# A change to a kernel

A Trainium2 kernel in Tile. Each change is traced through the code before it is run; then its result is given, and at the end why.

## The inputs

The reference program's inputs, by name, type and shape:

~~~text
x: float32 [4, 16, 16, 1024]
L0_conv_Wq: float32 [1024, 1024]
L0_conv_Wk: float32 [1024, 256]
L0_conv_Wv: float32 [1024, 256]
L0_conv_q_gamma: float32 [1024]
L0_conv_q_beta: float32 [1024]
L0_conv_q_mean: float32 [1024]
L0_conv_q_var: float32 [1024]
L0_conv_v_gamma: float32 [256]
L0_conv_v_beta: float32 [256]
L0_conv_v_mean: float32 [256]
L0_conv_v_var: float32 [256]
L0_conv_rel_pos_emb: float32 [31, 31, 256, 1]
L1_attn_W_attn: float32 [3072, 1024]
L1_attn_b_attn: float32 [3072]
L1_attn_W_proj: float32 [1024, 1024]
L1_attn_b_proj: float32 [1024]
L1_ffn_gate_w: float32 [1024, 8]
L1_ffn_gate_b: float32 [8]
L1_ffn_expert_w: float32 [8, 1024, 1024]
L1_ffn_expert_b: float32 [8, 1024]
~~~

## The kernel

This version passes the check below. Parts that the changes do not touch are left out, as marked.

~~~python
from contextlib import ExitStack
import concourse.bass as bass
import concourse.tile as tile
from concourse import mybir
from concourse.bass import ts
from concourse.masks import make_causal_mask, make_identity, make_upper_triangular
from concourse._compat import with_exitstack
F32 = mybir.dt.float32
I32 = mybir.dt.int32
AF = mybir.ActivationFunctionType
ALU = mybir.AluOpType
AX = mybir.AxisListType
PSUM = bass.MemoryType.PSUM
P = 128
C = 1024
NC = C // P
B = 4
M = 256
TOK = B * M
NT = TOK // P
HEADS0 = 4
BH = B * HEADS0
SIDE = 16
REL = 2 * SIDE - 1
BAND = 4
BANDS = ((3, 4), (2, 5), (1, 6), (0, 7))
GROUP = 32
H = 16
D = C // H
NPAIR = H // 2
E = 8
HALF = 512
BN_EPS = 0.001
EPS = 1e-5
NEG = -1e29
THRESHOLD = 0.1
Q = 4
LEFT = 96
SLOTS = 4 * P + LEFT
SHORT = (0, E - 1)
@with_exitstack
def kernel_body(
    ctx: ExitStack,
# ... lines 44 to 51 left out
    q_mean: bass.AP,
    q_var: bass.AP,
    v_gamma: bass.AP,
    v_beta: bass.AP,
    v_mean: bass.AP,
    v_var: bass.AP,
    embT: bass.AP,
    W_attnT: bass.AP,
    b_qk: bass.AP,
    b_v: bass.AP,
    W_projT: bass.AP,
    b_proj: bass.AP,
    gate_w: bass.AP,
    gate_b: bass.AP,
    expert_w: bass.AP,
    expert_b: bass.AP,
    out: bass.AP,
):
    nc = tc.nc
    def pool(stack, name, bufs=1, **kw):
# ... lines 72 to 78 stand in the diff
    def big_tile(n, name, shape=(NC, TOK)):
        return big[n].tile([P, *shape], F32, tag="big", name=name)
    def w_tile(name, *parts, home=None, queue=nc.sync):
        w = (home or wpool).tile([P, NC, HALF], F32, tag="w", name=name)
        at = 0
        for part in parts:
            n = part.shape[1]
            queue.dma_start(w[:, :, at : at + n], part.rearrange("(c p) n -> p c n", p=P))
            at += n
        return w
    def mm(name):
        return ps.tile([P, HALF], F32, tag="mm", name=name)
    def tr(name):
        return ps.tile([P, HALF], F32, tag="tr", name=name)
    def inverse_root(dst, var, eps):
        nc.vector.tensor_scalar(dst, var, eps, None, ALU.add)
        nc.scalar.activation(dst, dst, AF.Sqrt)
        nc.vector.reciprocal(dst, dst)
    ident = const.tile([P, P], F32, tag="ident", name="ident")
    make_identity(nc, ident)
    x_home = ExitStack()
    x_pool = pool(x_home, "x_pool", side="right")
    dram = ctx.enter_context(tc.tile_pool(name="dram", bufs=1, space=bass.MemoryType.DRAM))
    x_rows = dram.tile([TOK, C], F32, name="x_rows")
# ... lines 103 to 107 left out
    def normalised(row, of, mean, rstd):
        less = small.tile([P, 1], F32, tag="ln_less", name="ln_less")
        done = nc.vector.scalar_tensor_tensor(less, mean, -1.0, rstd, ALU.mult, ALU.mult)
        nc.scalar.activation(
            row.rearrange("p (f c i) -> p c f i", f=Q, c=NC),
            of.rearrange("p (c f i) -> p c f i", c=NC, f=Q),
            AF.Identity,
            bias=less,
            scale=rstd,
        )
        return done
    def quarters_of(rows, row):
        for f in range(Q):
            nc.sync.dma_start(row[ts(f, 32), :, :], rows[:, f, :].rearrange("(g j) c -> j g c", j=32))
# ... lines 122 to 127 left out
    def layer_norm(ln, t, on_pe=False):
        stats = small.tile([P, 2, 6], F32, tag="ln_stats", name=f"ln1_stats{t}")
        for j in range(2):
            nc.vector.bn_stats(stats[:, j, :], xs[t][:, ts(j, HALF)])
        mv = small.tile([P, 2], F32, tag="ln_mv", name=f"ln1_mv{t}")
        nc.vector.bn_aggr(mv, stats)
        rstd = small.tile([P, 1], F32, tag="ln_rstd", name=f"ln1_rstd{t}")
        inverse_root(rstd, mv[:, 1:2], EPS)
        if on_pe:
            less = small.tile([P, 1], F32, tag="ln_less", name=f"ln1_less{t}")
            nc.vector.scalar_tensor_tensor(less, mv[:, 0:1], -1.0, rstd, ALU.mult, ALU.mult)
            for j in range(2):
                nc.scalar.activation(ln[:, ts(j, HALF)], xs[t][:, ts(j, HALF)], AF.Identity, bias=less, scale=rstd)
            return
        normalised(ln, xs[t], mv[:, 0:1], rstd)
    def turn_by_rows(ln, t, quarters, turns):
        rows = turns.tile([P, Q, C // Q], F32, tag="rows", name=f"ln1_rows{t}")
        nc.sync.dma_start(rows.rearrange("n f c -> n (f c)"), ln)
        quarters_of(rows, quarters)
    def turn_on_pe(ln, banks):
        for j, pt in enumerate(banks):
            for c in range(4):
                nc.tensor.transpose(pt[:, ts(c, P)], ln[:, (4 * j + c) * P : (4 * j + c + 1) * P], ident)
    def turned_on_pe(dst, t, banks):
        for j, pt in enumerate(banks):
            nc.scalar.copy(dst[:, 4 * j : 4 * j + 4, ts(t, P)], pt.rearrange("p (c n) -> p c n", c=4))
    in_order, bp_home = ExitStack(), ExitStack()
    with ExitStack() as layer0:
# ... lines 156 to 163 left out
        for i, a in enumerate((v_gamma, v_beta, v_mean, v_var)):
# ... lines 165 to 168 left out
        with ExitStack() as projection:
# ... lines 170 to 174 left out
            first_root = small.tile([P, 1], F32, tag="first_root", name="first_root", bufs=1)
# ... lines 176 to 180 left out
            at = 0
            for band in (b for both in BANDS for b in both):
                rows = min(BAND, REL - BAND * band)
                nc.sync.dma_start(
                    emb[:, :, at : at + rows, :].rearrange("p c i j -> p c (i j)"),
                    embT[:, :, BAND * REL * band : (BAND * band + rows) * REL],
                )
                at += rows
            chunks = {}
            def group_means(c):
                stats = small.tile([P, B, 6], F32, tag="gn_stats", name=f"gn_stats{c}")
                mv = small.tile([P, B, 2], F32, tag="gn_mv", name=f"gn_mv{c}")
                for b in range(B):
                    nc.vector.bn_stats(stats[:, b, :], xn[:, c, ts(b, M)])
                    nc.vector.bn_aggr(mv[:, b, :], stats[:, b, :])
                pm = tr(f"gn_pm{c}")
                nc.tensor.matmul(pm[:, :B], average, mv[:, :, 0], start=True, stop=True)
                chunks[c] = mv, pm
            def group_spreads(c):
                mv, pm = chunks[c]
                mean = small.tile([P, B], F32, tag="gn_mean", name=f"gn_mean{c}")
                nc.vector.tensor_copy(mean, pm[:, :B])
                spread = small.tile([P, B], F32, tag="gn_spread", name=f"gn_spread{c}")
# ... lines 204 to 206 left out
                pv = tr(f"gn_pv{c}")
                nc.tensor.matmul(pv[:, :B], average, spread, start=True, stop=True)
                chunks[c] = mean, pv
            def group_norm(c):
                mean, pv = chunks[c]
                rstd = small.tile([P, B], F32, tag="gn_rstd", name=f"gn_rstd{c}")
                inverse_root(rstd, pv[:, :B], EPS)
                less = small.tile([P, B], F32, tag="gn_less", name=f"gn_less{c}")
                nc.vector.scalar_tensor_tensor(less, mean, -1.0, rstd, ALU.mult, ALU.mult)
                for b in range(B):
                    nc.scalar.activation(
                        xn[:, c, ts(b, M)],
                        xn[:, c, ts(b, M)],
                        AF.Identity,
                        bias=less[:, b : b + 1],
                        scale=rstd[:, b : b + 1],
# ... lines 223 to 233 left out
            def q_out(pq, kc, t, q_s=None):
                if q_s is None:
                    q_s = projw.tile([P, HALF], F32, tag="q_s", name=f"q_s{kc}_{t}", bufs=3)
                nc.vector.tensor_mul(q_s, pq, q_scale[:, ts(kc, HALF)])
                for hl in range(2):
                    rows = slice(hl * 64, hl * 64 + 64)
                    for kl in range(2):
                        (nc.gpsimd if kl == hl else nc.vector).tensor_add(
                            q0[kl * 64 : kl * 64 + 64, kc, :, :, 2 * t + hl].rearrange("p i j -> p (i j)"),
                            q_s[rows, ts(kl, M)],
                            q_shift[rows, kc * HALF + kl * M : kc * HALF + (kl + 1) * M],
                        )
            two = ps.tile([P, 2, HALF], F32, tag="sc", name="pq_two", bufs=1)
            early = [mm(f"pq0_{t}") for t in range(3)] + [two[:, 0, :], two[:, 1, :], tr("pq1_2")]
            def keep_warm(n):
                for _ in range(n):
                    nc.tensor.matmul(early[0][:, :P], average, average, start=True, stop=True)
            with tc.manual_schedule():
# ... lines 252 to 257 left out
                for c in range(NC):
                    for t, pq in enumerate(early):
# ... lines 260 to 262 left out
                        elif t == (3 if c == 0 else 2) and c + 1 < NC:
                            group_spreads(c + 1)
                            group_norm(c + 1)
                    if c == NC - 4:
                        nc.vector.tensor_scalar(var_q, var_q, BN_EPS, None, ALU.add)
                        nc.scalar.activation(var_q, var_q, AF.Sqrt)
                    elif NC - 4 < c < NC - 1:
                        n = c - (NC - 3)
                        nc.vector.reciprocal(var_q[:, ts(n, M)], var_q[:, ts(n, M)])
                nc.vector.reciprocal(var_q[:, HALF:], var_q[:, HALF:])
                batch_norms()
            for t, pq in enumerate(early):
                q_out(pq, t // 3, t % 3)
            for kc in range(2):
                pq = mm(f"pq{kc}_3")
# ... lines 278 to 292 left out
            for n in (1, 2, 3, 5, 4, 7, 6):
                for pair, ((a11, a12, a21, a22), (c11, c12, c21, c22), (s1, s2, s3, s4)) in enumerate(pairs):
# ... lines 295 to 316 left out
                    if n == 6:
                        q_out(c12, 1, 4 + 2 * pair, c12)
                        q_out(c21, 0, 5 + 2 * pair, c21)
                        q_out(c22, 1, 5 + 2 * pair, c22)
# ... lines 321 to 323 left out
                elif n == 3:
                    nc.vector.tensor_sub(b22, b22, b11)
                    nc.vector.tensor_sub(b21, b21, b22)
            w_kv = w_tile("w_kv", Wk, Wv)
            k_q = l0.tile([P, B, 2, M], F32, tag="k_q", name="k_q")
            for t in range(NT):
                b, kc = divmod(t, 2)
                pk = (tr if t % 2 else mm)(f"pk{t}")
                for c in range(NC):
                    for kl in range(2):
                        nc.tensor.matmul(
                            pk[kl * 64 : kl * 64 + 64, :M],
                            xn[:, c, ts(b, M)].rearrange("p (d r) -> p r d", r=4)[:, 2 * kc + kl, :],
                            w_kv[:, c, :M],
# ... lines 338 to 340 left out
                top = small.tile([P, 1], F32, tag="k_top", name=f"k_top{t}")
                nc.vector.tensor_reduce(top, pk[:, :M], AX.X, ALU.max, negate=True)
                k_e = projw.tile([P, M], F32, tag="k_e", name=f"k_e{t}")
                total = small.tile([P, 1], F32, tag="k_total", name=f"k_total{t}")
                nc.scalar.activation(k_e, pk[:, :M], AF.Exp, bias=top, accum_out=total)
                nc.vector.reciprocal(total, total)
                nc.vector.tensor_scalar(k_q[:, b, kc, :], k_e, total, None, ALU.mult)
        def content(b, ih):
            heads = slice(b * HEADS0, b * HEADS0 + HEADS0)
            for mh in range(2):
                pc = (tr if mh else mm)(f"pc{ih}_{b}_{mh}")
# ... lines 352 to 366 left out
        def bands(k, half, band, n, first, T):
            rows = min(BAND, REL - BAND * band)
            for i in range(n):
                ni = first + i
                start = SIDE - 1 - ni
                for mh in range(2):
                    lo = max(BAND * band - start, mh * S2)
                    hi = min(BAND * band + rows - start, mh * S2 + S2)
                    if lo < hi:
                        at = half * 64 + (lo + start - BAND * band) * SIDE
                        to = s0[(lo - mh * S2) * SIDE : (hi - mh * S2) * SIDE, mh, ni, :, :]
                        moves.append((k, ni, to, T[at : at + (hi - lo) * SIDE, i, :, :]))
# ... lines 379 to 383 left out
        for k, ((low, high), T) in enumerate(zip(BANDS, homes)):
# ... lines 385 to 391 left out
            for n0 in range(0, SIDE, group):
                pT = mm(f"pT{k}_{n0}")
                out_T = pT[:, : group * BH * n_i].rearrange("p (j i h) -> p j i h", j=group, h=BH)
                for g in range(group):
                    nj = n0 + g
                    at = SIDE - 1 - nj
                    rows = sum(both) // SIDE
                    window = tpool.tile([P, 2, rows, SIDE], F32, tag="window", name=f"window{k}_{nj}", bufs=6, padded_shape=[P, 2, S2, SIDE])
                    (nc.vector if k > 1 and nj % 2 else nc.gpsimd).tensor_copy(window, emb[:, :, S2 * k : S2 * k + rows, at : at + SIDE])
# ... lines 401 to 411 left out
            for half, band in enumerate((low, high)):
# ... lines 413 to 417 left out
        a11, a12, a21, a22 = (w_kv[:, 4 * j : 4 * j + 4, M + i * P : M + (i + 1) * P] for i in range(2) for j in range(2))
        b11, b12, b21, b22 = (xn[:, 4 * j : 4 * j + 4, ts(l, HALF)] for j in range(2) for l in range(2))
        c11, c12, c21, c22 = (v_T[:, i, ts(l, HALF)] for i in range(2) for l in range(2))
        s_w = tpool.tile([P, 3, NC // 2, P], F32, tag="s_w", name="s_w", bufs=1)
        s1, s2, s4 = (s_w[:, i, :, :] for i in range(3))
        sums_of_A(a11, a12, a21, a22, s1, s2, s4)
        def v_product(n, a, b):
            bank = (mm if n % 2 else tr)(f"pv_{n}")
# ... lines 426 to 429 left out
        nc.scalar.copy(c22, p1)
        nc.vector.tensor_copy(c21, p1)
        nc.vector.tensor_sub(b11, b12, b11)
        p2 = v_product(2, a12, b21)
        nc.vector.tensor_add(c11, p2, c22)
        nc.vector.tensor_sub(b12, b12, b22)
        p3 = v_product(3, s4, b22)
        nc.vector.tensor_add(c12, p3, c22)
# ... lines 438 to 440 left out
        nc.vector.tensor_add(c12, p5, c12)
        nc.vector.tensor_add(c22, p5, c22)
        p7 = v_product(7, a21, b12)
        nc.vector.tensor_add(c21, p7, c21)
        nc.vector.tensor_add(c22, p7, c22)
        p6 = v_product(6, s2, b22)
        for to in (c12, c21, c22):
            nc.vector.tensor_add(to, p6, to)
        p4 = v_product(4, a22, b21)
        nc.vector.tensor_add(c21, p4, c21)
        for j in range(2):
            for th in range(2):
                nc.scalar.activation(
# ... lines 454 to 456 left out
                    bias=vp[:, 1, j : j + 1],
                    scale=vp[:, 0, j : j + 1],
                )
        x_at = x_pool.tile([P, NT, C], F32, tag="x", name="x_at")
        xs = [x_at[:, t, :] for t in range(NT)]
        late = pool(x_home, "late", 2, side="right")
        tiles = [(b, nt) for nt in (1, 0) for b in range(B)]
        for b, nt in tiles:
            t = 2 * b + nt
            nc.gpsimd.dma_start(xs[t], x[ts(t, P), :])
        ln1 = big_tile(1, "ln1")
        turns = layer0.enter_context(tc.tile_pool(name="turns0", bufs=3, space=bass.MemoryType.DRAM))
        ln_rows = wpool.tile([P, 4, C], F32, tag="w", name="ln_rows")
# ... lines 470 to 472 left out
        def spread(i):
            b, nt = tiles[i]
            t = 2 * b + nt
            if i == 0:
                content(b, nt)
            if i + 1 < NT:
                content(*tiles[i + 1])
            for hp in range(2):
                py = mm(f"py{t}_{hp}")
                for hl in range(2):
                    bh = b * HEADS0 + 2 * hp + hl
                    for mh in range(2):
                        nc.tensor.matmul(
                            py[:, ts(hl, M)],
                            s0[:, mh, ts(nt, S2), :, bh].rearrange("p i j -> p (i j)"),
                            v_T[:, mh, ts(b, M)],
# ... lines 489 to 493 left out
        def turn_quarters(i):
            of, quarters = to_turn[i]
            turn(ln1[:, :, ts(of, P)], quarters)
        spare = [
            of[:, :C].rearrange("p (f c) -> p f c", f=Q)
            for of in (emb.rearrange("p c i j -> p (c i j)"), s_w.rearrange("p a c n -> p (a c n)"))
        ]
        in_order.enter_context(tc.manual_schedule())
        for i in range(NT - 1):
            t = spread(i)
            quarters = None
            if i < NT - 2:
                if i < NT - 4:
                    quarters = spare[i % 2]
                else:
                    quarters = late.tile([P, Q, C // Q], F32, tag="xg", name=f"ln1_quarters{t}")
            to_turn.append((t, quarters))
            layer_norm(ln_rows[:, i % 3, :], t, i >= NT - 2)
            if i >= 2:
                turn_quarters(i - 2)
            if i < NT - 2:
                turn_by_rows(ln_rows[:, i % 3, :], t, quarters, turns)
                if i == 3:
                    w_v = [w_tile("w_v0", W_attnT[:, 2 * C : 2 * C + HALF])]
                nc.gpsimd.tensor_add(xs[t], xs[t], bp)
                nc.gpsimd.dma_start(x_rows[ts(t, P), :], xs[t])
            else:
                nc.sync.dma_start(x_rows[ts(t, P), :], xs[t])
        t = spread(NT - 1)
        nc.sync.dma_start(x_rows[ts(t, P), :], xs[t])
        s_v = big_tile(0, "s_v", (2, 3, NC // 2, M))
# ... lines 525 to 531 stand in the diff
        v1 = [l1.tile([P, NT, M], F32, tag=f"v1_{g}", name=f"v1_{g}") for g in range(4)]
        b11, b12, b21, b22 = (ln1[:, 4 * j : 4 * j + 4, ts(l, HALF)] for j in range(2) for l in range(2))
        n_products = 0
        def product(name, stationary, moving, n, tag=None):
            nonlocal n_products
            n_products += 1
            bank = (tag or (mm if n_products % 2 else tr))(name)[:, :n]
            for c in range(NC // 2):
                nc.tensor.matmul(bank, stationary(c), moving(c), start=(c == 0), stop=(c == NC // 2 - 1))
            return bank
        def blocks_v(r):
            return [w_v[r][:, 4 * j : 4 * j + 4, ts(i, M)] for i in range(2) for j in range(2)]
        def one(r, t, n, tag=None):
            a11, a12, s3, a22 = blocks_v(r)
            s1, s2, s4 = (s_v[:, r, i, :, :] for i in range(3))
            a = (a11, a12, s4, a22, s1, s2, s3)[n - 1]
            b = {1: b11, 2: b21, 3: b22, 7: b12}[n] if n in (1, 2, 3, 7) else T[{4: 2, 5: 0, 6: 1}[n]]
            return product(f"pv{r}_{t}_{n}", lambda c: b[:, c, ts(t, P)], lambda c: a[:, c, :], M, tag)
        def homes(r, t):
            return [v1[2 * r + i][:, 4 * l + t, :] for i in range(2) for l in range(2)]
# ... lines 552 to 554 left out
        def second(r, t, bank):
            c11, c12, c21, c22 = homes(r, t)
            nc.vector.tensor_add(c11, bank, c22)
        def sums_of_B(some):
            def of(block):
                return block.rearrange("p c (u o n) -> p c u o n", o=2, n=P)[:, :, :, some, :]
            d11, d12, d21, d22, t0, t1, t2 = (of(block) for block in (b11, b12, b21, b22, *T))
# ... lines 562 to 567 left out
        def others_v(r, t):
            c11, c12, c21, c22 = homes(r, t)
            nc.vector.tensor_add(c22, one(r, t, 6), c22)
            nc.vector.tensor_add(c21, one(r, t, 7), c22)
            nc.vector.tensor_add(c12, c12, c22)
            p5 = one(r, t, 5)
            nc.vector.tensor_add(c12, p5, c12)
            nc.vector.tensor_add(c22, p5, c21)
            nc.vector.tensor_add(c21, one(r, t, 4), c21)
# ... lines 577 to 581 left out
        seconds = [first(0, 1, tr, tr), first(0, 3, mm, tr)]
        layer_norm(ln_rows[:, (NT - 1) % 3, :], t, True)
        two = ps.tile([P, 2, HALF], F32, tag="sc", name="ln_two", bufs=1)
# ... lines 585 to 587 left out
        turn_quarters(NT - 3)
        for done in seconds:
            second(*done)
        second(*first(0, 0, mm, mm))
        banks = tr("ln_pt0"), mm("ln_pt1")
        turn_on_pe(ln_rows[:, (NT - 1) % 3, :], banks)
        turned_on_pe(ln1, t, banks)
        second(*first(0, 2, tr, tr))
        x_home.close()
        sums = ExitStack()
        s_pool = pool(sums, "s_pool", 2, side="right")
        l1w = pool(attention, "l1w", 2)
        T = [s_pool.tile([P, NC // 2, HALF], F32, tag=f"T{i}", name=f"T{i}", bufs=1) for i in range(3)]
        w_v.append(w_tile("w_v1", W_attnT[:, 2 * C + HALF :]))
        in_time = (1, 3, 0, 2)
        odd, even = sums_of_B(1), sums_of_B(0)
        next(odd), next(odd), next(even)
        for t in in_time:
            nc.scalar.copy(homes(0, t)[1], one(0, t, 3))
        for t in in_time:
# ... lines 608 to 616 stand in the diff
        nc.gpsimd.tensor_sub(step_qk, bqk[:, NPAIR:], bqk[:, :NPAIR])
        in_order.close()
        for t in range(4):
            second(*first(1, t))
        for t in range(4):
# ... lines 622 to 628 stand in the diff
        def sums_qk(pair):
            S[pair] = s_pool.tile([P, 3, NC // 2, P], F32, tag="S", name=f"S_qk{pair}")
            sums_of_A(*blocks_qk(pair), *(S[pair][:, i, :, :] for i in range(3)))
# ... lines 632 to 642 stand in the diff
            a, b = {
                1: (a11, b11),
                2: (a12, b21),
                3: (s4, b22),
                4: (a22, T[2]),
                5: (s1, T[0]),
                6: (s2, T[1]),
                7: (s3, b12),
            }[n]
            of = product(f"pqk{pair}_{n}", lambda c: a[:, c, :], lambda c: b[:, c, :], HALF)
            if n == 1:
                nc.scalar.activation(c22, of, AF.Identity, bias=bqk[:, pair : pair + 1])
# ... lines 655 to 820 stand in the diff
    table = rows.rearrange("t (f c) -> (t f) c", f=Q)
    keep_pool = pool(ctx, "keep")
    gather = keep_pool.tile([P, E, NT * Q], I32, tag="gather", name="gather")
    slot = keep_pool.tile([P, E, 2, NT], F32, tag="slot", name="slot")
    add = keep_pool.tile([P, E, NT], I32, tag="add", name="add")
    most_i = keep_pool.tile([P, 1], I32, tag="most_i", name="most_i")
    lists = ps.tile([P, 2, HALF], F32, tag="sc", name="lists", bufs=1)
    weights = ExitStack()
    w_even, t_pool = pool(weights, "w_even", 2), pool(weights, "t_pool")
    def half_weights(e, r, home, name="w_e", queue=nc.sync):
        return w_tile(f"{name}{e}_{r}", expert_w[e][:, ts(r, HALF)], home=home, queue=queue)
    def expert_bias(e, home, name="w_e", tag="bias", bufs=1, queue=nc.sync):
        bias = home.tile([P, Q, C // Q], F32, tag=tag, name=f"{name}_bias{e}", bufs=bufs).rearrange("p a b -> p (a b)")
        queue.dma_start(bias, expert_b[e].partition_broadcast(P))
        return bias
    def fetch(e, k, home, name="w_e", bufs=None, slots=P):
        row = home.tile([P, Q, C // Q], F32, tag="xg", name=f"{name}_xg{e}_{k}", bufs=bufs)
        for g in range(slots // 32):
            nc.gpsimd.indirect_dma_start(
                out=row[:, g, :],
                out_offset=None,
                in_=table[: (TOK - P) * Q, :] if e in SHORT else table,
                in_offset=bass.IndirectOffsetOnAxis(ap=gather[:, e, k * Q + g : k * Q + g + 1], axis=0),
            )
        return row
    def weighted(gate, row_T, w, bias, home, name, between={}):
        y = home.tile([P, C], F32, tag="ye", name=f"{name}_ye", bufs=3)
        for j in range(2):
            pe = mm(f"{name}_pe{j}")
            for c in range(NC):
                nc.tensor.matmul(pe, row_T[:, c, :], w[j][:, c, :], start=(c == 0), stop=(c == NC - 1))
                between.get((j, c), lambda: None)()
            between.get(j, lambda: None)()
            nc.vector.tensor_add(y[:, ts(j, HALF)], pe, bias[:, ts(j, HALF)])
            nc.scalar.mul(y[:, ts(j, HALF)], y[:, ts(j, HALF)], gate())
        return y
    def add_rows(e, k, y, slots=P):
        nc.gpsimd.indirect_dma_start(
            out=out[: TOK - P, :] if e in SHORT else out,
            out_offset=bass.IndirectOffsetOnAxis(ap=add[:slots, e, k : k + 1], axis=0),
            in_=y[:slots, :],
            in_offset=None,
            compute_op=ALU.add,
        )
    def by_rows(e, tiles, w, bias, home, name):
        tiles = list(tiles)
# ... lines 867 to 873 left out
        def turned(k, row):
            row_T = home.tile([P, NC, P], F32, tag="row_T", name=f"{name}_xg_T{e}_{k}", bufs=3)
            turn(row_T, row)
            return row_T
        fetched = [fetch(e, k, home, name) for k in tiles[:2]]
        ready = [turned(tiles[0], fetched[0])]
        for n, k in enumerate(tiles):
            if n + 2 < len(tiles):
                fetched.append(fetch(e, tiles[n + 2], home, name))
            if n + 1 < len(tiles):
                ready.append(turned(tiles[n + 1], fetched[n + 1]))
            add_rows(e, k, weighted(lambda: gates(k), ready[n], w, bias, home, f"{name}{e}_{k}"))
    with ExitStack() as gating:
# ... lines 887 to 891 left out
        for g in range(Q):
# ... lines 893 to 900 left out
        nc.vector.tensor_scalar(
            from_end, token.unsqueeze(2).to_broadcast([P, NT, E]), -1.0, TOK - 1.0, ALU.mult, ALU.add
# ... lines 903 to 906 left out
        for f in range(Q):
# ... lines 908 to 910 left out
        copies = l2.tile([P, Q, Q, 32], F32, tag="copies", name="copies")
        nc.vector.memset(copies, 0.0)
        for g in range(Q):
            nc.vector.tensor_copy(
                copies[ts(g, 32), g, :, :], ident[ts(g, 32), ts(g, 32)].unsqueeze(1).to_broadcast([32, Q, 32])
            )
        before = l2.tile([P, P], F32, tag="before", name="before")
        make_upper_triangular(nc, before, diag=False)
# ... lines 919 to 923 left out
        def first_stats(t):
            half_stats[t] = small.tile([P, 2, 6], F32, tag="ln_stats", name=f"ln2_stats{t}")
            nc.vector.bn_stats(half_stats[t][:, 0, :], xs[t][:, :HALF])
        def normalise(t):
# ... lines 928 to 931 left out
            mv = small.tile([P, 2], F32, tag="ln_mv", name=f"ln2_mv{t}")
            nc.vector.bn_aggr(mv, stats)
            rstd = small.tile([P, 1], F32, tag="ln_rstd", name=f"ln2_rstd{t}")
            inverse_root(rstd, mv[:, 1:2], EPS)
            row = l2w.tile([P, C], F32, tag="ye", name=f"row{t}", bufs=3)
            if t < NT - 2:
                normalised(row, xs[t], mv[:, 0:1], rstd)
                nc.sync.dma_start(rows[ts(t, P), :], row)
                row = l2w.tile([P, Q, C // Q], F32, tag="xg", name=f"quarters{t}")
                quarters_of(rows[ts(t, P), :].rearrange("n (f c) -> n f c", f=Q), row)
            else:
                for j in range(2):
                    half = slice(j * HALF, j * HALF + HALF)
                    nc.vector.tensor_scalar(row[:, half], xs[t][:, half], mv[:, 0:1], rstd, ALU.subtract, ALU.mult)
            nc.sync.dma_start(out[ts(t, P), :], xs[t])
            return row
        def turn_rows(t, row):
            row_T = l2w.tile([P, NC, P], F32, tag="row_T", name=f"row_T{t}", bufs=3)
# ... lines 950 to 952 left out
            for j in range(2):
                pt = tr(f"row{t}_pt{j}")
# ... lines 955 to 957 left out
            by_quarter = l2w.tile([P, Q, C // Q], F32, tag="xg", name=f"by_quarter{t}")
            nc.scalar.copy(
                by_quarter.rearrange("p f (c i) -> p c f i", c=NC),
                row.rearrange("p (c f i) -> p c f i", c=NC, f=Q),
            )
            nc.sync.dma_start(rows[ts(t, P), :], by_quarter.rearrange("p f c -> p (f c)"))
            return row_T
        def gate_sums(tiles):
            n = len(tiles)
            parts = tr(f"parts{tiles[0]}")[:, : n * P]
            for i, t in enumerate(tiles):
                for c in range(NC):
                    nc.tensor.matmul(
                        parts[ts(c % Q, 32), ts(i, P)], gw[:, c, :], turned_rows[t][:, c, :], start=(c < Q), stop=(c >= Q)
                    )
            sums = l2w.tile([P, n * P], F32, tag="ye", name=f"sums{tiles[0]}", bufs=3, padded_shape=[P, C])
# ... lines 974 to 977 left out
        def gate(tiles, sums):
            n = len(tiles)
            pg = tr(f"pg{tiles[0]}")
# ... lines 981 to 983 left out
            nc.vector.tensor_copy(
                listed[:, :, :, 0], token[:, tiles[0] : tiles[0] + n].unsqueeze(2).to_broadcast([P, n, E])
            )
            weight = listed[:, :, :, 1]
            top, fix, keep = of_tiles("g_top", n), of_tiles("g_fix", n), of_tiles("g_keep", n, E)
            nc.vector.tensor_add(
                weight, pg[:, : n * E].rearrange("p (n e) -> p n e", n=n), gb.unsqueeze(1).to_broadcast([P, n, E])
            )
            nc.vector.tensor_reduce(top, weight, AX.X, ALU.max, negate=True)
            if n == 1:
                nc.scalar.activation(weight, weight, AF.Exp, bias=top)
            else:
                nc.vector.tensor_add(weight, weight, top.unsqueeze(2).to_broadcast([P, n, E]))
                nc.scalar.activation(weight, weight, AF.Exp)
            return listed, top, fix, keep
        def thresholds(listed, top, fix, keep):
            weight = listed[:, :, :, 1]
            all_of = top.unsqueeze(2).to_broadcast([P, top.shape[1], E])
            nc.vector.tensor_reduce(top, weight, AX.X, ALU.add)
            nc.vector.reciprocal(top, top)
# ... lines 1004 to 1006 left out
            nc.vector.tensor_reduce(top, weight, AX.X, ALU.add)
            nc.vector.tensor_scalar(fix, top, 0.0, None, ALU.is_equal)
            nc.vector.tensor_add(top, top, fix)
            nc.vector.reciprocal(top, top)
            nc.vector.tensor_mul(weight, weight, all_of)
            return listed, keep
        def place(tiles, listed, keep):
            n, t0 = len(tiles), tiles[0]
            for i, t in enumerate(tiles):
                nc.vector.tensor_add(kept[:, t + 1, :], kept[:, t, :], keep[:, i, :])
            pp = tr(f"pp{t0}")[:, : n * E]
# ... lines 1018 to 1022 left out
            nc.vector.tensor_scalar(slot, keep, -1.0, 1.0, ALU.mult, ALU.add)
            nc.vector.tensor_mul(slot, slot, from_end[:, t0 : t0 + n, :])
            nc.vector.tensor_add(slot, slot, pp.rearrange("p (n e) -> p n e", n=n))
            at = l2w.tile([P, 3, n, E], I32, tag="at", name=f"at{t0}", padded_shape=[P, 3, 3, E])
# ... lines 1027 to 1088 left out
        def stage(n, t):
            tiles = together[t]
# ... lines 1091 to 1136 left out
        def load_table(function):
            of = small.tile([P, 1], F32, tag="first", name="first", bufs=1)
# ... lines 1139 to 1184 left out
        w, bias, step, T, T3, A, S = {0: w0}, {0: bias0[0]}, {}, {}, {}, {}, {}
# ... lines 1186 to 1207 left out
        last = SLOTS // P
        def get(e, k):
            row[e, k] = fetch(e, k, two, bufs=3, slots=LEFT if k == last else P)
# ... lines 1211 to 1219 left out
        def row_sums(e, pair):
            S[e, pair] = two.tile([P, 3, NC // 2, P], F32, tag="S", name=f"S{e}_{pair}")
            blocks = (A[e, pair][:, i, 4 * j : 4 * j + 4, :] for i in range(2) for j in range(2))
# ... lines 1223 to 1229 left out
            p1, u2, u3, u4, u5 = (two.tile([P, HALF], F32, tag="U", name=f"U{i}_{name}", bufs=5) for i in range(5))
# ... lines 1231 to 1260 left out
        def left_over(e):
            d = e - 1
            between = {0: lambda: (fourth_sum(e), put(e, 1), get(e, 3)), 1: lambda: row_sums(e, 0)}
            get(e, 2)
            y_d, y_e = (l2w.tile([P, C], F32, tag="ye", name=f"left{e}_{i}", bufs=3) for i in range(2))
            for j in range(2):
                bank = (tr if j else mm)(f"left{e}_{j}")
                for c in range(NC):
                    a = A[d, last][:, c, :] if j == 0 or c < NC // 2 else A[d, "sum"][:, c - NC // 2, :]
                    for i in range(Q):
                        stationary, of = (a[:, ts(i, 32)], d) if i < Q - 1 else (A[e, last][:, c, 64:LEFT], e)
# ... lines 1272 to 1280 left out
            for j in range(2):
# ... lines 1282 to 1291 left out
                other = two.tile([P, HALF], F32, tag="U", name=f"other{e}_{j}", bufs=5)
# ... lines 1293 to 1299 left out
        with tc.manual_schedule():
# ... lines 1301 to 1330 left out
            for e in range(E):
# ... lines 1332 to 1335 left out
                between = {
# ... lines 1337 to 1356 left out
                if e + 1 < E:
                    bias[e + 1] = expert_bias(e + 1, l2w, tag="xg", bufs=2)
                    between = {
# ... lines 1360 to 1371 left out
                else:
                    between = {
# ... lines 1374 to 1391 left out
    with tc.If(count > SLOTS), ExitStack() as rest:
        w_rest, l3 = pool(rest, "w_rest", 4), pool(rest, "l3", 3)
        for e in range(E):
            w_e = [half_weights(e, r, w_rest, "w_r") for r in range(2)]
            tiles = range(SLOTS // P, NT - 1 if e in SHORT else NT)
# ... lines 1397 to 1399 left out
    def get(name):
        return np.asarray(inputs[name])
# ... lines 1402 to 1431 left out
def kernel(**inputs):
# ... lines 1433 to 1437 left out
    for name, a in _laid_out(inputs).items():
        a = np.ascontiguousarray(a)
        arrays[f"in_{name}_dram"] = a
        args.append(nc.dram_tensor(f"in_{name}_dram", a.shape, mybir.dt.from_np(a.dtype), kind="ExternalInput").ap())
    args.append(nc.dram_tensor("out_0_dram", (TOK, C), F32, kind="ExternalOutput").ap())
# ... lines 1443 to 1446 left out
~~~

## The check

Each version is built for the chip and then run in the instruction-level simulator with its race detector on. The run must end, and the outputs must be finite and agree with the reference within bounds. A version can fail by a data race, a semaphore race, a deadlock, NaN or inf, wrong values, a read of memory that it has not written, or a refusal by the build. The simulator fills memory that was never written with NaN and refuses most reads of bytes that still belong to an earlier tile. Tile gives a tile its slot at its first write; tiles of one tag take their slots in the order in which the code first writes them, while other ready work may be reordered; a deadlock over slots is found when the kernel is built.

## Change 1, to the kernel above

~~~diff
--- before.py
+++ after.py
@@ -72,7 +72,13 @@
         return stack.enter_context(tc.tile_pool(name=name, bufs=bufs, reuse_waits="tile", **kw))
     const = pool(ctx, "const")
     small = pool(ctx, "small", 4)
-    ps = ctx.enter_context(tc.tile_pool(name="ps", bufs=3, space=PSUM))
+    bank_home = ctx.enter_context(ExitStack())
+    ps = None
+    def share_banks(name, each):
+        nonlocal ps
+        bank_home.close()
+        ps = bank_home.enter_context(tc.tile_pool(name=name, bufs=each, reuse_waits="tile", space=PSUM))
+    share_banks("ps", 3)
     right, left = (ctx.enter_context(ExitStack()) for _ in range(2))
     big = [pool(right, "big0", side="right"), pool(left, "big1")]
     wpool = pool(right, "wpool", 2, side="right")
@@ -525,7 +531,7 @@
     with ExitStack() as attention:
         l1 = pool(attention, "l1")
         turns = attention.enter_context(tc.tile_pool(name="turns", bufs=3, space=bass.MemoryType.DRAM))
-        mask = l1.tile([P, 3, P], F32, tag="mask", name="mask")
+        mask = l1.tile([P, P], F32, tag="mask", name="mask")
         bqk = l1.tile([P, 2 * NPAIR], F32, tag="bqk", name="bqk")
         step_qk = l1.tile([P, NPAIR], F32, tag="step_qk", name="step_qk")
         bv = l1.tile([P, NPAIR], F32, tag="bv", name="bv")
@@ -608,9 +614,7 @@
             others_v(0, t)
             if t == 1:
                 next(even)
-        nc.gpsimd.memset(mask[:, 1, :], 0.0)
-        make_causal_mask(nc, mask[:, 0, :], NEG)
-        make_causal_mask(nc, mask[:, 2, :], NEG)
+        make_causal_mask(nc, mask, NEG)
         nc.gpsimd.dma_start(bqk, b_qk)
         nc.gpsimd.dma_start(bv, b_v.rearrange("(n p) -> p n", p=P))
         sums_v(1, nc.gpsimd)
@@ -622,7 +626,10 @@
             nc.scalar.copy(homes(1, t)[1], one(1, t, 3))
         for t in range(4):
             others_v(1, t)
-        w_qk, qk, S, U = {}, {}, {}, {}
+        w_qk, qk, S = {}, {}, {}
+        def load_qk(g):
+            w_qk[g] = w_tile(f"w_qk{g}", W_attnT[:, ts(g, M)], W_attnT[:, C + g * M : C + (g + 1) * M])
+        load_qk(0)
         def blocks_qk(pair):
             g, at = pair // 2, (pair % 2) * P
             return [w_qk[g][:, 4 * j : 4 * j + 4, i * M + at : i * M + at + P] for i in range(2) for j in range(2)]
@@ -632,11 +639,8 @@
         def project_qk(pair, n):
             g = pair // 2
             if n == 1:
-                if pair % 2 == 0:
-                    w_qk[g] = w_tile(f"w_qk{g}", W_attnT[:, ts(g, M)], W_attnT[:, C + g * M : C + (g + 1) * M])
                 qk[pair] = l1w.tile([P, 2, TOK], F32, tag="qk", name=f"qk{pair}")
-                if pair not in S:
-                    sums_qk(pair)
+                sums_qk(pair)
             a11, a12, s3, a22 = blocks_qk(pair)
             s1, s2, s4 = (S[pair][:, i, :, :] for i in range(3))
             c11, c12, c21, c22 = (qk[pair][:, i, ts(l, HALF)] for i in range(2) for l in range(2))
@@ -655,166 +659,163 @@
             elif n == 2:
                 nc.vector.tensor_add(c11, of, c22)
             elif n == 6:
+                nc.vector.tensor_add(c12, of, c22)
+            elif n == 7:
+                nc.vector.scalar_tensor_tensor(c22, of, step_qk[:, pair : pair + 1], c12, ALU.add, ALU.add)
+            elif n == 4:
+                nc.vector.tensor_add(c21, of, c22)
+            elif n == 5:
+                nc.vector.tensor_add(c12, of, c12)
                 nc.vector.tensor_add(c22, of, c22)
-            elif n == 7:
-                nc.vector.scalar_tensor_tensor(c12, of, step_qk[:, pair : pair + 1], c22, ALU.add, ALU.add)
-            elif n == 4:
-                nc.vector.tensor_add(c21, of, c12)
-            elif n == 5:
-                U[pair] = l1w.tile([P, HALF], F32, tag="U", name=f"U_qk{pair}", bufs=1)
-                nc.vector.tensor_add(U[pair], of, c22)
-                nc.vector.tensor_add(c22, of, c12)
             else:
-                nc.vector.tensor_add(c12, of, U[pair])
-        def scores(pair, b):
-            psc = ps.tile([P, 2, HALF], F32, tag="sc", name=f"sc{pair}_{b}", bufs=1)
-            for qt in (1, 0):
-                for h in range(2):
-                    part = slice(h * D, h * D + D)
-                    nc.tensor.matmul(
-                        psc[:, h, qt * P : qt * P + (qt + 1) * P],
-                        qk[pair][part, 0, b * M + qt * P : b * M + (qt + 1) * P],
-                        qk[pair][part, 1, b * M : b * M + (qt + 1) * P],
-                        start=True,
-                        stop=True,
-                    )
-            s = l1w.tile([P, 2, 3 * P], F32, tag="s", name=f"s{pair}_{b}", bufs=1)
-            by_quarter = l1w.tile([P, Q, 6, 32], F32, tag="s_q", name=f"s_q{pair}_{b}")
-            def blocks(h, qt):
-                return by_quarter[:, :, 3 * h + qt : 3 * h + 1 + 2 * qt, :].rearrange("p f b i -> p b f i")
-            nc.vector.scalar_tensor_tensor(
-                s,
-                psc[:, :, : 3 * P],
-                1.0 / D**0.5,
-                mask.rearrange("p a b -> p (a b)").unsqueeze(1).to_broadcast([P, 2, 3 * P]),
-                ALU.mult,
-                ALU.add,
-            )
-            top = small.tile([P, 2, 2], F32, tag="top", name=f"top{pair}_{b}")
-            total = small.tile([P, 2, 2], F32, tag="total", name=f"total{pair}_{b}")
+                nc.vector.tensor_add(c12, of, c12)
+        def scores(d):
+            psc = ps.tile([P, 4, HALF], F32, tag="sc", name=f"sc{d}", bufs=1)
+            for k, (pair, b) in enumerate(doubles[d]):
+                for qt in (1, 0):
+                    for h in range(2):
+                        part = slice(h * D, h * D + D)
+                        nc.tensor.matmul(
+                            psc[:, 2 * k + h, qt * P : qt * P + (qt + 1) * P],
+                            qk[pair][part, 0, b * M + qt * P : b * M + (qt + 1) * P],
+                            qk[pair][part, 1, b * M : b * M + (qt + 1) * P],
+                            start=True,
+                            stop=True,
+                        )
+            by_quarter = l1w.tile([P, Q, 12, 32], F32, tag="s_q", name=f"s_q{d}", bufs=1)
+            def blocks(k, qt):
+                return by_quarter[:, :, 3 * k + qt : 3 * k + 1 + 2 * qt, :].rearrange("p f b i -> p b f i")
+            last = psc.rearrange("p k (t n) -> p k t n", t=2)[:, :, :, :P]
+            nc.vector.tensor_add(last, last, mask.unsqueeze(1).unsqueeze(1).to_broadcast([P, 4, 2, P]))
+            top = small.tile([P, 2, 4], F32, tag="top", name=f"top{d}")
+            total = small.tile([P, 2, 4], F32, tag="total", name=f"total{d}")
             for qt in range(2):
                 cols = slice(qt * P, qt * P + (qt + 1) * P)
-                nc.vector.tensor_reduce(top[:, qt, :], s[:, :, cols], AX.X, ALU.max, negate=True)
-                for h in range(2):
+                nc.vector.tensor_reduce(top[:, qt, :], psc[:, :, cols], AX.X, ALU.max, negate=True)
+            nc.vector.tensor_scalar(top, top, 1.0 / D**0.5, None, ALU.mult)
+            for k in range(4):
+                for qt in range(2):
+                    cols = slice(qt * P, qt * P + (qt + 1) * P)
                     nc.scalar.activation(
-                        blocks(h, qt),
-                        s[:, h, cols].rearrange("p (b f i) -> p b f i", f=Q, i=32),
+                        blocks(k, qt),
+                        psc[:, k, cols].rearrange("p (b f i) -> p b f i", f=Q, i=32),
                         AF.Exp,
-                        bias=top[:, qt, h : h + 1],
-                        accum_out=total[:, qt, h : h + 1],
+                        bias=top[:, qt, k : k + 1],
+                        scale=1.0 / D**0.5,
+                        accum_out=total[:, qt, k : k + 1],
                     )
             return blocks, total, by_quarter
-        def scored(pair, b, blocks, total, by_quarter):
+        def scored(d, blocks, total, by_quarter):
             nc.vector.reciprocal(total, total)
-            for h in range(2):
+            for k in range(4):
                 for qt in range(2):
                     nc.gpsimd.tensor_mul(
-                        blocks(h, qt),
-                        blocks(h, qt),
-                        total[:, qt, h : h + 1].unsqueeze(2).unsqueeze(3).to_broadcast([P, 1 + qt, Q, 32]),
+                        blocks(k, qt),
+                        blocks(k, qt),
+                        total[:, qt, k : k + 1].unsqueeze(2).unsqueeze(3).to_broadcast([P, 1 + qt, Q, 32]),
                     )
-            rows = turns.tile([P, Q, 6 * 32], F32, tag="rows", name=f"s_rows{pair}_{b}")
+            rows = turns.tile([P, Q, 12 * 32], F32, tag="rows", name=f"s_rows{d}")
             nc.sync.dma_start(rows.rearrange("q f r -> q (f r)"), by_quarter.rearrange("p f b i -> p (f b i)"))
-            s_rows = l1w.tile([P, Q, 6 * 32], F32, tag="s_rows", name=f"s_rows{pair}_{b}")
+            s_rows = l1w.tile([P, Q, 12 * 32], F32, tag="s_rows", name=f"s_rows{d}", bufs=1)
             for f in range(Q):
                 nc.sync.dma_start(s_rows[ts(f, 32), :, :], rows[:, f, :].rearrange("(g j) r -> j g r", j=32))
             return s_rows
-        def turned(pair, b, s_rows):
-            s_T = l1w.tile([P, 2, 3 * P], F32, tag="s_T", name=f"s_T{pair}_{b}", bufs=1)
+        def turned(d, s_rows):
+            s_T = l1w.tile([P, 4, 3 * P], F32, tag="s_T", name=f"s_T{d}", bufs=1)
             nc.vector.transpose(
-                s_T.rearrange("p h (b g j) -> p g (h b) j", b=3, g=Q),
+                s_T.rearrange("p k (b g j) -> p g (k b) j", b=3, g=Q),
                 s_rows.rearrange("p g (b i) -> p g b i", i=32),
             )
             return s_T
-        def values(pair, b, s_T):
-            g, off = pair // 2, (pair % 2) * P
-            pa = mm(f"pa{pair}_{b}")
-            for kt in range(2):
-                for h in range(2):
-                    nc.tensor.matmul(
-                        pa[h * D : h * D + D, kt * P : M],
-                        v1[g][:, 2 * b + kt, off + h * D : off + (h + 1) * D],
-                        s_T[:, h, 2 * kt * P : (kt + 2) * P],
-                        start=(kt == 0),
-                        stop=(kt == 1),
-                    )
-            nc.vector.tensor_scalar(y_T[:, pair, ts(b, M)], pa[:, :M], bv[:, pair : pair + 1], None, ALU.add)
+        def values(d, s_T):
+            pa = mm(f"pa{d}").rearrange("p (k n) -> p k n", k=2)
+            for k, (pair, b) in enumerate(doubles[d]):
+                g, off = pair // 2, (pair % 2) * P
+                for kt in range(2):
+                    for h in range(2):
+                        nc.tensor.matmul(
+                            pa[h * D : h * D + D, k, kt * P :],
+                            v1[g][:, 2 * b + kt, off + h * D : off + (h + 1) * D],
+                            s_T[:, 2 * k + h, 2 * kt * P : (kt + 2) * P],
+                            start=(kt == 0),
+                            stop=(kt == 1),
+                        )
+            (pair, b), (other, _) = doubles[d]
+            if pair == other:
+                nc.vector.tensor_scalar(
+                    y_T[:, pair, b * M : (b + 2) * M],
+                    pa.rearrange("p k n -> p (k n)"),
+                    bv[:, pair : pair + 1],
+                    None,
+                    ALU.add,
+                )
+            else:
+                for k, (pair, b) in enumerate(doubles[d]):
+                    nc.vector.tensor_scalar(y_T[:, pair, ts(b, M)], pa[:, k, :], bv[:, pair : pair + 1], None, ALU.add)
         y_T = big_tile(0, "y_T")
         w_p = []
-        def project_out(t, j, between={}):
-            po = mm(f"po{t}_{j}")
+        def project_out(t, j, between={}, in_turn=False):
+            po = (tr if in_turn and j == t % 2 else mm)(f"po{t}_{j}")
             for c in range(NC):
                 nc.tensor.matmul(po, y_T[:, c, ts(t, P)], w_p[j][:, c, :], start=(c == 0), stop=(c == NC - 1))
                 between.get(c, lambda: None)()
             nc.vector.tensor_add(xs[t][:, ts(j, HALF)], xs[t][:, ts(j, HALF)], po)
-        order = (1, 2, 6, 7, 4, 5, 3)
-        steps = [(pair, b) for pair in range(NPAIR - 2) for b in range(B)]
-        steps += [(pair, b) for b in range(B) for pair in (NPAIR - 2, NPAIR - 1)]
-        units = {}
-        for i in range(0, 4 * (NPAIR - 2), 4):
-            for n, at in zip(order, (0, 0, 1, 1, 2, 2, 3)):
-                units.setdefault(i + at, []).append((i // 4 + 1, n))
-        lag, written = 3, 21
-        for n in order:
+        pairs_in_turn = NPAIR - 2
+        doubles = [((pair, b), (pair, b + 1)) for pair in range(pairs_in_turn) for b in (0, 2)]
+        doubles += [((NPAIR - 2, b), (NPAIR - 1, b)) for b in range(B)]
+        units = {2 * pair - 2: ([(pair, n) for n in (1, 2, 6, 7)], []) for pair in range(1, NPAIR - 1)}
+        units |= {2 * pair - 1: ([(pair, n) for n in (4, 5, 3)], []) for pair in range(1, NPAIR - 2)}
+        units |= {
+            11: ([(6, 4)], [(7, 1), (7, 2), (7, 6)]),
+            12: ([(7, 7), (7, 4), (6, 5)], [(6, 3)]),
+            13: ([(7, 5)], [(7, 3)]),
+        }
+        outs = {14: ((0, 0), (1, 0)), 15: ((2, 0), (0, 1)), 16: ((1, 1), (2, 1)), 17: ((3, 0),)}
+        lag = 2
+        for n in (1, 2, 6, 7, 4, 5, 3):
             project_qk(0, n)
+        share_banks("ps_pairs", 2)
         soft, turned_s = {}, {}
-        for i in range(written):
-            for unit in units.get(i, ()):
-                project_qk(*unit)
-            if i >= lag:
-                values(*steps[i - lag], turned_s.pop(i - lag))
-            made = scores(*steps[i])
-            if i + 1 >= lag:
-                turned_s[i + 1 - lag] = turned(*steps[i + 1 - lag], soft.pop(i + 1 - lag))
-            soft[i] = scored(*steps[i], *made)
-        units = {
-            21: ([(6, 6), (6, 7)], []),
-            22: ([(6, 4)], []),
-            23: ([(6, 5)], [(7, 1)]),
-            24: ([(7, 2)], [(7, 6)]),
-            25: ([(7, 7), (7, 4)], []),
-            26: ([(6, 3)], [(7, 5)]),
-            27: ([(7, 3)], []),
-        }
-        out_at = {28: (0, 0), 29: (1, 0), 30: (2, 0), 31: (0, 1), 32: (1, 1), 33: (2, 1), 34: (3, 0)}
         with tc.manual_schedule():
-            for i in range(written, len(steps) + lag):
-                if i == written:
+            for d in range(len(doubles) + lag):
+                if d % 4 == 0 and d < 12:
+                    load_qk(d // 4 + 1)
+                elif d == 12:
                     w_p.append(w_tile("w_p0", W_projT[:, :HALF]))
-                if i == 28:
+                elif d == 14:
                     w_p.append(w_tile("w_p1", W_projT[:, HALF:]))
                     sums.close()
                     x_pool = pool(x_home, "xb", side="right")
                     xs = [x_pool.tile([P, C], F32, tag=f"x{t}", name=f"xb{t}") for t in range(NT)]
                     bp = pool(bp_home, "bp", side="right").tile([P, C], F32, tag="bp", name="bp")
                     nc.gpsimd.dma_start(bp, b_proj.partition_broadcast(P))
-                if 28 <= i < 32:
-                    for t in range(2 * (i - 28), 2 * (i - 28) + 2):
+                if 14 <= d < 16:
+                    for t in range(4 * (d - 14), 4 * (d - 14) + 4):
                         nc.gpsimd.dma_start(xs[t], x_rows[ts(t, P), :])
-                if 32 <= i < 34:
-                    b, nt = tiles[NT - 34 + i]
+                if 16 <= d:
+                    b, nt = tiles[NT - 18 + d]
                     t = 2 * b + nt
                     nc.gpsimd.tensor_add(xs[t], xs[t], bp)
-                s_T = turned_s.pop(i - lag)
-                ahead, behind = units.get(i, ((), ()))
-                for unit in ahead:
-                    project_qk(*unit)
                 def values_and_scores():
-                    values(*steps[i - lag], s_T)
-                    return scores(*steps[i]) if i < len(steps) else None
-                made = []
-                if i in out_at:
-                    project_out(*out_at[i], {NC - 2: lambda: made.append(values_and_scores())})
+                    if d >= lag:
+                        values(d - lag, turned_s.pop(d - lag))
+                    made = scores(d) if d < len(doubles) else None
+                    if 0 < d <= len(doubles):
+                        turned_s[d - 1] = turned(d - 1, soft.pop(d - 1))
+                    if made:
+                        soft[d] = scored(d, *made)
+                ahead, behind = units.get(d, ((), ()))
+                for pair, n in ahead:
+                    project_qk(pair, n)
+                if d in outs:
+                    project_out(*outs[d][0], {NC - 2: values_and_scores}, True)
+                    for out_of in outs[d][1:]:
+                        project_out(*out_of, {}, True)
                 else:
-                    made.append(values_and_scores())
-                for unit in behind:
-                    project_qk(*unit)
-                if i + 1 - lag < len(steps):
-                    turned_s[i + 1 - lag] = turned(*steps[i + 1 - lag], soft.pop(i + 1 - lag))
-                if made[0]:
-                    soft[i] = scored(*steps[i], *made[0])
-                if i == 22:
-                    sums_qk(7)
+                    values_and_scores()
+                for pair, n in behind:
+                    project_qk(pair, n)
+        share_banks("ps_rest", 3)
         bp_home.close()
     left.close()
     rows = dram.tile([TOK, C], F32, name="rows")
~~~

### Trace

1. Hunks in order.
- PSUM pool: `share_banks` closes one pool and opens another under the name `ps`.
- `mask` shrinks from `[P, 3, P]` to `[P, P]`, with one `make_causal_mask`.
- `load_qk` now loads `w_qk`, tag "w". `U` goes, and S is made at each n == 1.
- `project_qk` uses c12 and c22 in swapped roles.
- `scores`, `scored`, `turned` and `values` work on doubles: "sc" `[P, 4, HALF]`; "s_q", "s_rows", "s_T" with one slot each; tag "s" gone.
- `project_out` may use `tr`. The loop runs over 16 doubles with lag 2, with new `units` and `outs`; `share_banks` stands before and after it.

2. PSUM banks. "ps": mm 3 + tr 3 + sc 2 = 8. "ps_pairs": mm 2 + tr 2 + sc 4 = 8. "ps_rest": 3 + 3 + 2 for `lists` = 8. `mm` and `tr` read `ps` when called, and `nonlocal ps` rebinds it. The first `close()` acts on an empty stack. The banks fit.

3. SBUF in l1w, bytes per partition. Before: qk 16384, U 2048, s 3072, s_q 6144, s_rows 6144, s_T 3072, total 36864. After: 16384 + 6144 + 6144 + 6144 = 34816. The mask shrinks too, so there is no growth.

4. Does the algebra hold? New n=6: c12 = p1+p6. n=7: c22 = p7 + step + c12. n=4: c21 = p4 + c22. n=5: c12 += p5, c22 += p5. n=3: c12 += p3. The old code gave c12 = p3+p5+p6+p1 and c22 = p5+p7+step+p6+p1. They are equal, and each operation has a single PSUM input, `of`.

5. Are the projections ready? Pair 1 runs at d=0 (1,2,6,7) and d=1 (4,5,3), and scores(2) uses it. Middle: pair 4 at d=6 and 7, used at d=8. At d=12, doubles[12] = ((6,0),(7,0)) needs c11 and c21: (6,4) is at d=11, (7,2) is behind at d=11, and (7,4) is ahead at d=12. At d=14, b=2 needs c12 and c22: (6,3) at d=12 and (7,3) at d=13. All are in time.

6. Slots of qk (2): qk[2] at d=2 takes that of qk[0], last read by scores(1). qk[7], behind at d=11, takes that of qk[5], last read by scores(11), which `values_and_scores()` issues before `behind`. S[7] takes the slot of S[5], last used at d=9.

7. Slots of "w" (2): w_qk0 follows w_v0; w_qk1 at d=0 follows w_v1; w_qk2 at d=4 follows w_qk0, done at d=1; w_qk3 at d=8 follows w_qk1, done at d=5. w_p0 at d=12 follows w_qk2 (done at d=9), and w_p1 at d=14 follows w_qk3 (done at d=13). `sums.close()` at d=14 is also past the last product. No cycle appears.

8. Scores. Double member k and head h have bank 2k+h, so the two row tiles never share a bank. qt=1 writes columns 128:384 and qt=0 writes 0:128. `last` takes 0:128 and 256:384, the two diagonal key blocks, all written. The add has one PSUM input and one SBUF input with an fp32 output, which the Trainium skill's PSUM page permits for VectorE. The mask broadcast is `[P, 4, 2, P]`, three free dimensions. -1e29 scaled by 1/8 still gives exp 0. `top` is the negated maximum, also scaled, so exp's argument is (x - max)/8. The values match the old ones.

9. One-slot tags. At a middle trip d the order is values(d-2), scores(d), turned(d-1), scored(d). s_T(d-1) is written after values(d-2) has read s_T(d-2). s_q(d) follows the DMA of s_q(d-1) issued in the previous trip. s_rows(d) follows `turned(d-1)`. The order is feasible. At d=17 `turned_s.pop(15)` finds the tile made at d=16.

10. Layout. `blocks(k, qt)` takes 3k or 3k+1:3k+3 of 12 blocks. "p g (k b) j" has uniform step 128 over 12 groups. In `values`, kt=0 writes columns 0:256 of half k with start, and kt=1 accumulates on 128:256. The k=1 start clears bits of the whole bank on its quadrants (Trainium skill, PSUM page), but the k=0 sums are complete by then and their data stay.

11. mm slots with `project_out`. At d=17, (3,0) holds one mm bank and `pa17` the other; two slots suffice. At d=14, 15 and 16 the first output takes `tr`.

12. Question: does `project_out` read y_T only after `values` wrote it? Its loop is
`nc.tensor.matmul(po, y_T[:, c, ts(t, P)], w_p[j][:, c, :], ...)` and then `between.get(c, lambda: None)()`.
With `{NC - 2: values_and_scores}` the callback runs after matmul c=6 and before c=7. At d=14 outs gives (0,0) first, so t=0, which reads tokens 0:128, batch 0. Matmuls c=0 to 5 read pairs 0 to 5, written by values(0) to values(11), the last at d=13. Matmul c=6 reads y_T[:, 6, 0:128].

13. Who writes those bytes? y_T[:, 6] for b=0 comes from doubles[12] = ((6,0),(7,0)), so from values(12). With `values(d - lag, ...)` and lag 2 that is d=14, inside the callback. The callback comes after matmul c=6. No earlier writer exists: values(11) is pair 5, b=2 and 3. In the old code steps[24] = (6,0) had its values at i=27 and only steps[25] = (7,0) fell in the callback at i=28, so c=6 was ready and just c=7 had to follow. Merging pairs 6 and 7 into one double moved pair 6 past its reader.

14. What does c=6 meet? y_T is the "big" tile of big0. The region starts at element 6144, exactly where s_v (2·3·4·256 = 6144 elements) ends, so it holds bytes of an older tile in that slot, such as xn. No dependency repairs this: the only write of this tile to those bytes comes later in program order, so it can only be held behind the read. The manual schedule keeps the code's order as well.

15. Remaining places. At d=15, (2,0) reads batch 1 at c=6 before values(13), the same fault. (1,0) at d=14 follows values(12) and is sound. At d=16, (1,1) reads batch 0, long written. At d=17, (3,0) reads batch 1, written at d=15. xs loads at d=14 and 15 precede their additions, and `tiles[NT - 18 + d]` gives indices 6 and 7 as before.

16. Weighing. The banks, slots, algebra and softmax close by the lines above. One fault is certain on every schedule: at d=14 matmul c=6 of po0_0 reads y_T[:, 6, 0:128] before values(12) writes it. The simulator should refuse bytes that still belong to an earlier tile. Were they let through, they would give wrong values in output tiles 0 and 2. The forecast is a read of another tile's or unwritten data.

Verdict before the run: it reads memory that it has not written, or goes out of bounds (chance of passing: 4 in 100).

### Result

The version read memory that it had not written, or went out of bounds.

~~~text
RuntimeError: Attempt to read data for sbuf tensor y_T_2242 (id: 219) accessed memory that's potentially conflicting with
  - s0_892 (line 86, id: 100)
~~~

## Trying a fix

Steps 12 to 14 of the trace found this fault: `y_T_2242` is the `y_T` whose slice 6 matmul c=6 of `po0_0` reads before `values(12)`. The older owner is `s0_892`, not step 14's example `xn`; line 86 is the `big_tile` return. The callback belongs after c=5.

~~~diff
--- before.py
+++ after.py
@@ -809,5 +809,5 @@
                     project_qk(pair, n)
                 if d in outs:
-                    project_out(*outs[d][0], {NC - 2: values_and_scores}, True)
+                    project_out(*outs[d][0], {NC - 3: values_and_scores}, True)
                     for out_of in outs[d][1:]:
                         project_out(*out_of, {}, True)
~~~

After c=5 the callback writes pairs 6 and 7 before c=6 and c=7 read them, at d=14 and again at d=15 for `(2, 0)`. Slices 0 to 5 come from doubles up to 11, done by d=13. The open sum sits in its own bank, and at d=17 `po3_0` and `pa15` fill the two mm slots. TensorE waits for VectorE, which needs only matmuls already issued. A later, hidden fault is the main risk. Chance of passing: 90 in 100.

The patched version passed the check.

The pass confirms that running the callback after c=5 is enough at d=14 and d=15; the patched version was not run on a chip. The patch cures the fault and gives up one output matmul ahead of the callback, also at d=16 and 17, whose first outputs did not need it. "needs only matmuls already issued" is false: the addition in `values` also reads `bv`, loaded by DMA.

## Why change 1 failed

The deciding rule comes from the code: a read issued before its producer gets older data, and a write later in the code can only wait behind that read. The simulator refused the read; a chip would sum the stale values. Before the change, pairs 6 and 7 of a batch were separate steps, so pair 6 was written one trip earlier and the callback still held only pair 7, read by the last matmul.

The trace in hindsight. Steps 12 and 13 decided it, finding the true cause. Step 14's element count of 6144 is right; its example of the older tile is not. Step 11's "`pa17` the other" is false: at d = 17 the call is `values(15)`, so the tile is `pa15`; the count of two banks stands. Step 15's repeat at d = 15 is real by the code and was not shown by a run of its own; the same edit removes it. The pass of the patched version settles that the banks, slots, algebra and softmax layout of steps 2 to 11 meet the check.

To carry over. When a change merges two work items that were issued in successive trips, recheck every callback placed between a consumer's matmuls: where it writes what that consumer reads, it must run before the consumer's first read of any of the merged items' chunks, not only before the last.
